# A change to a kernel

A Trainium2 kernel in raw Bass. Each change is traced through the code before it is run; then its result is given, and at the end why.

## The inputs

From the reference program:

~~~python
kernel_name = 'mk_gnn_preln_d1_gnn_r32_4738a3'
~~~

The reference program's inputs, by name, type and shape:

~~~text
x: float32 [3125, 128]
src: int32 [103125]
dst: int32 [103125]
L0_gnn_W_in: float32 [128, 256]
L0_gnn_b_in: float32 [256]
L0_gnn_router_W: float32 [3, 512, 8]
L0_gnn_router_b: float32 [3, 8]
L0_gnn_weak_W: float32 [3, 4, 256, 256]
L0_gnn_weak_b: float32 [3, 4, 256]
L0_gnn_strong_W1: float32 [3, 4, 256, 512]
L0_gnn_strong_b1: float32 [3, 4, 512]
L0_gnn_strong_W2: float32 [3, 4, 512, 256]
L0_gnn_strong_b2: float32 [3, 4, 256]
L0_gnn_conf_W: float32 [3, 256, 1]
L0_gnn_conf_b: float32 [3, 1]
L0_gnn_W_out: float32 [256, 128]
L0_gnn_b_out: float32 [128]
~~~

## The kernel

This version passes the check below. Parts that the changes do not touch are left out, as marked.

~~~python
import concourse.bass as bass
from concourse import mybir
from contextlib import ExitStack
F32 = mybir.dt.float32
F32R = mybir.dt.float32r
BF16 = mybir.dt.bfloat16
F16 = mybir.dt.float16
I32 = mybir.dt.int32
U32 = mybir.dt.uint32
ACT = mybir.ActivationFunctionType
ALU = mybir.AluOpType
AX = mybir.AxisListType
P = 128
EPS = 1e-5
def gnn_program(nc, x, edges, dst, w_in, b_in, route_w, route_b, pieces, weak_b, b1, b2, w_out, b_out, out):
    N, IN = x.shape
    E = edges.shape[0]
    LAYERS, _, KR, NE1 = route_w.shape
    NE = NE1 - 1
    NWEAK = weak_b.shape[1]
    NSTRONG = NE - NWEAK
    WQ = pieces.shape[1]
    KH = KR // 2
    H = KH * P
    KF = b1.shape[2] // NSTRONG
    OUT = w_out.shape[2]
    NB = (N + P - 1) // P
    LROWS = N - (NB - 1) * P
    WIN = 16
    CH = 5
    PCH = 2
    CAP = CH * P
    GROUPS = (N + WIN - 1) // WIN
    GP = P // WIN
    GBODY = 2 * GP
    SLOTS = GBODY * CH
    MW = NB * WIN
# ... lines 38 to 49 stand in the diff
    starts_dram = nc.dram_tensor("starts_scratch", (2 * P,), I32)
    at_upper_dram = nc.dram_tensor("at_upper_scratch", (NB, P, NB * P), BF16)
    slot_x = nc.dram_tensor("slot_inputs", (XROWS, H), F32)
    slot_y = nc.dram_tensor("slot_results", (YROWS, H), F32)
    with ExitStack() as ctx:
        def sb(name, shape, dt, c=ctx):
            return c.enter_context(nc.sbuf_tensor(name, list(shape), dt))
        def sem(name):
            return ctx.enter_context(nc.semaphore(name))
        h_hi = sb("h_hi", [P, NB, H], F32R)
        h_lo = sb("h_lo", [P, NB, H], F32R)
        h_logits = sb("h_logits", [P, NB, NE1], F32)
        rdeg = sb("rdeg", [P, NB], F32)
        route_sb = sb("route_sb", [P, LAYERS, KR, NE1], F32)
        route_b_sb = sb("route_b_sb", [1, LAYERS, NE1], F32)
# ... lines 65 to 69 left out
        region_0 = sb("region_0", [P, NE], F32)
# ... lines 71 to 73 left out
        bank = [ctx.enter_context(nc.psum_tensor(f"bank{i}", [P, 512], F32)) for i in range(8)]
        held = sem("held")
        def hold(eng, s, value):
            eng.wait_ge(s, value)
            eng.sem_inc(held, 1)
# ... lines 79 to 84 left out
        def parts_of_block(dve, b, u):
# ... lines 86 to 88 left out
            nc.vector.tensor_tensor(lo, h_new[:, u], hi, ALU.subtract).then_inc(parts_done, 1)
        def keep_block(act, n, b, u, logits=True):
# ... lines 91 to 94 left out
            if logits:
                hold(act, hl_done, n + 3)
                nc.scalar.activation(h_logits[:, bass.ds(b, 1)].rearrange("p o e -> p (o e)"),
                                     bank[4 + u][:, 0:NE1], ACT.Copy).then_inc(hl_kept, 1)
# ... lines 99 to 114 left out
        with ExitStack() as c1:
# ... lines 116 to 143 left out
            ed = sb1("ed", [P, 2, SLOTS, 2], I32)
# ... lines 145 to 148 left out
            col = sb1("col", [P, SLOTS], F32)
# ... lines 150 to 168 left out
            y_ready = sem("y_ready")
# ... lines 170 to 179 left out
            ed_in = [sem("ed_in0"), sem("ed_in1")]
            keys_ready = sem("keys_ready")
# ... lines 182 to 188 left out
            piece_free = sem("piece_free")
# ... lines 190 to 194 left out
            BODIES = TRIPS
            @block.sync
            def _(sp):
                sp.dma_start(x_all[:, 0:NB - 1], x[0:(NB - 1) * P, :].rearrange("(b p) f -> p b f", p=P)).then_inc(x_in, 16)
                sp.wait_ge(s_zero, 1)
                sp.dma_start(x_all[0:LROWS, NB - 1], x[(NB - 1) * P:N, :]).then_inc(x_in, 16)
# ... lines 201 to 204 left out
                sp.dma_start(b_in_sb[:], b_in.rearrange("(o f) -> o f", o=1).to_broadcast([P, H])).then_inc(s_wait, 16)
# ... lines 206 to 214 left out
                def fetch(b, par, count):
                    hold(sp, keys_ready, b + 1)
                    with sp.Fori(0, count) as g:
                        first = sp.value_load(start_row[0:1, bass.ds(b * GBODY + g, 1)], min_val=0, max_val=E - CAP)
                        sp.dma_start(ed[:, par, bass.ds(g * CH, CH), :],
                                     edges[bass.ds(first, CAP), :].rearrange("(p k) two -> p k two", k=CH)
                                     ).then_inc(ed_in[par], 16)
                def store(k, slot, uses):
                    hold(sp, rdeg_ready, k + 3)
                    sp.dma_start(at_dram[bass.ds(k, 1)].rearrange("o p c -> p (o c)"),
                                 piece[:, slot].rearrange("p s d -> p (s d)")).then_inc(at_stored[slot], 16)
# ... lines 226 to 239 stand in the diff
                    if par == 0:
                        sp.wait_ge(ed_in[0], 16 * GBODY * (BODIES // 2))
                        fetch(BODIES, 0, LASTG)
                store(NB - 1, 0, BODIES + 1)
            @block.gpsimd
            def _(pool):
# ... lines 246 to 265 left out
                nc.gpsimd.affine_select(out=identf[:], in_=identf[:], compare_op=ALU.not_equal, fill=1.0,
                                        base=0, pattern=[[-1, P]], channel_multiplier=1)
                nc.gpsimd.affine_select(out=before_b[:], in_=before_b[:], compare_op=ALU.is_gt, fill=0.0,
                                        base=0, pattern=[[1, P]], channel_multiplier=-1)
                pool.drain().then_inc(s_const, 1)
                pool.wait_ge(idx_ready, 1)
                for k in range(2):
                    nc.gpsimd.indirect_dma_start(
                        out=rows_i[:, k, :], out_offset=None, in_=dst.rearrange("(p k) -> p k", p=ROWS),
                        in_offset=bass.IndirectOffsetOnAxis(ap=row_idx[:, k:k + 1], axis=0),
                        bounds_check=ROWS - 1, oob_is_err=False).then_inc(rows_in[k], 16)
# ... lines 277 to 292 left out
            def _(act):
                act.sem_inc(win_evac, 4)
                act.sem_inc(hT_ready, 2)
                act.sem_inc(hl_kept, 2)
                act.sem_inc(h0_ready, 2)
                act.wait_ge(s_const, 1)
                act.wait_ge(var_ready, 1)
                nc.scalar.activation(std[:], mv[:, :, 1], ACT.Sqrt, bias=epsc[:, 0:1]).then_inc(std_ready, 1)
                def relu(b):
                    act.wait_ge(yT_done, b + 1)
                    act.wait_ge(proj_done, b + 1)
                    nc.scalar.activation(h0[:, b % 2], bank[b % 2][:, 0:P], ACT.Relu).then_inc(h0_ready, 1)
# ... lines 305 to 309 left out
                def evacuate(n, gi, slot):
                    act.wait_ge(win_done, n + 5)
                    nc.scalar.activation(piece[:, slot, :, (gi % GP) * WIN:(gi % GP + 1) * WIN],
                                         bank[gi % 4][:, 0:MW].rearrange("p (s d) -> p s d", d=WIN),
                                         ACT.Copy).then_inc(win_evac, 1)
# ... lines 315 to 327 stand in the diff
                act.wait_ge(s_cleared, 4 * BODIES * 16)
            @block.vector
            def _(dve):
                dve.sem_inc(keys_ready, 2)
                dve.sem_inc(rdeg_ready, 2)
# ... lines 333 to 347 left out
                nc.vector.tensor_scalar(row_idx[:], full_rows[:], float(ROWS - 1), None, ALU.min).then_inc(idx_ready, 1)
# ... lines 349 to 351 left out
                for b in range(NB):
                    nc.vector.tensor_scalar(x_all[:, b, :], x_all[:, b, :], mv[:, b, 0:1], rstd[:, b:b + 1],
                                            ALU.subtract, ALU.mult).then_inc(y_ready, 1)
# ... lines 355 to 363 left out
                nc.vector.tensor_scalar(start_i[:], start_f[:], float(E - CAP), None, ALU.min).then_inc(start_ready, 1)
# ... lines 365 to 372 left out
                def keys(b, par, n):
# ... lines 374 to 386 left out
                    dve.drain().then_inc(keys_ready, 1)
# ... lines 388 to 402 left out
                def reciprocal_degree(k, slot):
# ... lines 404 to 406 left out
                    nc.vector.reciprocal(rdeg[:, bass.ds(k, 1)], rdeg[:, bass.ds(k, 1)]).then_inc(rdeg_ready, 1)
                with dve.Fori(0, BODIES // 2) as i:
                    for par in range(2):
                        dve.wait_ge(ed_in[par], 16 * GBODY * (i + 1))
# ... lines 411 to 416 left out
                dve.wait_ge(ed_in[0], 16 * (GBODY * (BODIES // 2) + LASTG))
# ... lines 418 to 426 left out
            def _(pe):
                pe.sem_inc(win_done, 4)
                pe.sem_inc(proj_done, 2)
                pe.sem_inc(hT_done, 2)
                pe.sem_inc(hl_done, 2)
                pe.sem_inc(deg_done, 2)
# ... lines 433 to 438 left out
                def transpose_x(b):
                    pe.wait_ge(y_ready, b + 1)
# ... lines 441 to 486 left out
        with ExitStack() as cg:
# ... lines 488 to 522 left out
            def _(sp):
# ... lines 524 to 526 left out
                with sp.Else():
                    sp.dma_start(g_ed[:], edges.rearrange("(p k) two -> p k two", p=ROWS)).then_inc(g_in, 16)
                    sp.sem_inc(g_free, 1)
                    with sp.Fori(0, NB) as b:
# ... lines 531 to 536 left out
                        sp.sem_inc(g_free, 1)
# ... lines 538 to 551 left out
            def _(dve):
# ... lines 553 to 555 left out
                with dve.Else():
                    dve.sem_inc(g_taken, 1)
                    dve.wait_ge(g_const, 1)
                    dve.wait_ge(g_in, 16)
                    src, to = g_ed[:, :, 0], g_ed[:, :, 1]
# ... lines 561 to 601 left out
            def _(pe):
# ... lines 603 to 605 left out
                with pe.Else():
                    pe.sem_inc(g_mult, 1)
# ... lines 608 to 614 left out
                    with pe.Fori(0, NB) as b:
                        hold(pe, g_taken, b + 1)
                        edge_of_block(True)
                        with pe.Fori(0, NCH) as c:
# ... lines 619 to 621 left out
                                nc.tensor.matmul(bank[j][:, 0:w], g_hot_s[:], g_hot_m[:, 512 * j:512 * j + w],
                                                 start=False, stop=False, skip_group_check=True)
                            nc.tensor.matmul(bank[BANKS][:, 0:1], g_hot_d[:], onesb[0:ROWS, 0:1], start=False, stop=False,
# ... lines 625 to 635 stand in the diff
        GFIRST, GOTHER = (NB - 1) // GOT + 1, (NB - 1) // GOT
        FIRST, SECOND = TRIPS + 1, TRIPS
        SC = 5
        assert NB % SC == 0
        def join(eng, n):
            eng.drain().then_inc(phase_end, 1)
# ... lines 642 to 653 stand in the diff
                for v in range(GOT):
                    collect(pool, y_got, l, GOT * i + v, v)
            collect(pool, y_got, l, NB - 1, 0, LROWS)
        def combine(dve, y_got, l, b, v, i, rows=P):
            n = NB * (l + 1) + b
            R = slice(0, rows)
            hold(dve, got[v], 32 * ((GOTHER if v else GFIRST) * l + i + 1))
            hold(dve, hT_done, n + 1)
            for k, part in enumerate((h_hi, h_lo)):
                nc.vector.scalar_tensor_tensor(y_got[R, v, k], y_got[R, v, k], g_all[R, bass.ds(b, 1), k],
                                               part[R, bass.ds(b, 1)].rearrange("p o f -> p (o f)"), ALU.mult, ALU.add)
            dve.drain()
            nc.vector.tensor_tensor(h_new[R, v % 2], y_got[R, v, 0], y_got[R, v, 1], ALU.add).then_inc(new_ready, 1)
        def in_pairs(eng, step):
            with eng.Fori(0, TRIPS) as i:
                for u in range(2):
                    step(2 * i + u, u, i)
            step(NB - 1, 0, TRIPS)
        with ExitStack() as c2:
            def sb2(name, shape, dt):
                return sb(name, shape, dt, c2)
# ... lines 675 to 687 stand in the diff
            stage = stage_f[:].rearrange("p (u f) -> p u f", u=2)
            x_rows = stage_f[:, 0:2 * H].rearrange("p (s f) -> p s f", s=2)
            v = stage_f[:, 2 * H:2 * H + 2 * TOK].rearrange("p (u n) -> p u n", u=2)
            w_hi = sb2("w_hi", [P, WQ, 512], F32R)
            w_lo = sb2("w_lo", [P, WQ, 512], F32R)
            bias = sb2("bias", [P, NE, H], F32)
            b1_sb = sb2("b1_sb", [P, NSTRONG * KF], F32)
            lg = sb2("lg", [P, NE1], F32)
            top = sb2("top", [P, 8], F32)
            idx = sb2("idx", [P, 8], U32)
# ... lines 698 to 709 left out
            slot_now = sb2("slot_now", [P, 2, 2], U32)
# ... lines 711 to 713 left out
            shift = sb2("shift", [P, NE], F32)
            taken = sb2("taken", [P, NE], F32)
            taken_i = sb2("taken_i", [P, NE], I32)
# ... lines 717 to 720 left out
            plan = sb2("plan", [1, 4 * NE], I32)
            zeroed = sem("zeroed")
# ... lines 723 to 731 left out
            agg_ready = sem("agg_ready")
            agg_free = sem("agg_free")
# ... lines 734 to 746 left out
            xl_ready = sem("xl_ready")
            unit_done = sem("unit_done")
            hi_ready = sem("hi_ready")
# ... lines 750 to 774 stand in the diff
                    join(eng, 3 * l + 1)
                    phase_b(l, False)
                    join(eng, 3 * l + 2)
                    phase_c(l)
                    join(eng, 3 * l + 3)
                phase_a(LAYERS - 1)
                join(eng, 3 * LAYERS - 2)
                phase_b(LAYERS - 1, True)
            assert TRIPS - 1 == 1 + WQ // 2
            def blocks_of_a(eng, step):
                step(0, 0, 0, None, 0)
                step(0, 1, 1, None, 1)
                with eng.Fori(1, TRIPS - 1) as i:
                    step(i, 2 * i, 0, 2 * i - 2, None)
                    step(i, 2 * i + 1, 1, 2 * i - 1, None)
                step(TRIPS - 1, NB - 3, 0, None, None)
                step(TRIPS - 1, NB - 2, 1, None, None)
                step(TRIPS, NB - 1, 0, None, NB - 1)
            def uses(l, b_turn, u):
                return (SECOND if u else FIRST) * l + b_turn
            @block.sync
            def _(sp):
# ... lines 797 to 813 left out
                def phase_a(l):
# ... lines 815 to 818 left out
                    def fast(i, b, u, q, end):
                        if end not in (0, 1):
                            load(b, u, uses(l, i, u))
# ... lines 822 to 833 left out
                def phase_b(l, last):
                    def rows(X, first):
                        hold(sp, xT_done, X + 1)
                        sp.dma_start(x_rows[:], slot_x[bass.ds(first, TOK), :].rearrange("(s p) f -> p s f", p=P)
# ... lines 838 to 875 stand in the diff
                act.sem_inc(aT_ready, 2)
# ... lines 877 to 887 stand in the diff
                        nc.scalar.activation(w_hi[:, bass.ds(q, 1)].rearrange("p o f -> p (o f)"), stage[:, u],
                                             ACT.Copy).then_inc(w_hi_done, 1)
                    def convert(m, u, use, upper=False):
                        hold(act, at_in[u], 16 * (use + 1))
                        hold(act, pass_done, m + 1)
                        at = at_in_sb[:, u].rearrange("p s d -> p (s d)")
                        if upper:
                            at = at.bitcast(BF16)
                        for c in range(NB // SC):
                            cols = slice(c * SC * P, (c + 1) * SC * P)
                            last = nc.scalar.activation(at_r[:, u].rearrange("p s d -> p (s d)")[:, cols], at[:, cols],
                                                        ACT.Copy)
                            last.then_inc(at_ready, 1)
                        act.drain().then_inc(at_used[u], 1)
                    def transposed(b, u):
                        hold(act, aT_done, NB * l + b + 1)
                        nc.scalar.activation(aT[:, u].rearrange("p k n -> p (k n)"), bank[2 + u][:, 0:H], ACT.Copy
# ... lines 905 to 908 left out
                    def fast(i, b, u, q, end):
# ... lines 910 to 913 left out
                        if end != NB - 1:
                            convert(NB * l + b + 1, 1 - u, uses(l, i + u, 1 - u))
                        if end != 0:
                            exponentials(b - 1)
                    def general(i, b, u, q, end):
                        n = NB * l + b
                        convert(2 * n, 0, n)
                        convert(2 * n + 1, 1, n, upper=True)
# ... lines 922 to 926 left out
                    with act.If(slow == 0):
                        convert(NB * l, 0, uses(l, 0, 0))
                        blocks_of_a(act, fast)
                    with act.Else():
                        blocks_of_a(act, general)
                    act.nop()
# ... lines 933 to 963 stand in the diff
            @block.vector
            def _(dve):
                dve.sem_inc(combined, GOT)
                dve.sem_inc(w_split, 2)
                dve.sem_inc(agg_ready, 2)
                dve.sem_inc(lg_taken, 1)
                dve.sem_inc(lo_ready, 2)
                dve.sem_inc(y_ready, 2)
                dve.wait_ge(zeroed, 1)
                def phase_a(l):
                    nc.vector.tensor_copy(next_slot[:], region_0[:])
                    dve.drain()
                    def weights(u, q):
                        hold(dve, w_hi_done, WQ * l + q + 1)
                        at = bass.ds(q, 1)
                        nc.vector.tensor_tensor(w_lo[:, at].rearrange("p o f -> p (o f)"), stage[:, u],
                                                w_hi[:, at].rearrange("p o f -> p (o f)"), ALU.subtract).then_inc(w_split, 1)
                    def mean(b, u):
# ... lines 982 to 988 stand in the diff
                        dve.wait_ge(lg_done, n + 1)
                        nc.vector.tensor_tensor(lg[:], bank[4][:, 0:NE1],
                                                h_logits[:, bass.ds(b, 1)].rearrange("p o e -> p (o e)"), ALU.add
# ... lines 992 to 994 left out
                        nc.vector.tensor_scalar(dz[:, 1:2], lg[:, NE:NE1], -1.0, None, ALU.mult)
                        dve.drain()
                        nc.vector.max_index(idx[:], top[:], lg[:, 0:NE])
                        nc.vector.tensor_tensor(dz[:, 0:1], top[:, 1:2], top[:, 0:1], ALU.subtract)
# ... lines 999 to 1007 left out
                        R = slice(0, LROWS if last else P)
                        nc.vector.tensor_tensor(member[R], hots[R, 0], hots[R, 1], ALU.add).then_inc(member_ready, 1)
                    def place(b, u):
                        n = NB * l + b
                        hold(dve, ex_ready, n + 1)
                        nc.vector.tensor_scalar(den[:], ex[:], 1.0, None, ALU.add)
# ... lines 1014 to 1016 left out
                        nc.vector.tensor_tensor(gt[:, 0:1], rec[:, 0:1], rec[:, 1:2], ALU.mult)
                        hold(dve, rank_done, n + 1)
                        nc.vector.tensor_tensor(pos[:], bank[5][:, 0:NE], next_slot[:], ALU.add)
                        dve.drain()
                        nc.vector.tensor_tensor(gt[:, 1:2], gt[:, 0:1], ex[:, 0:1], ALU.mult)
                        nc.vector.tensor_tensor(prod[:], hots[:], pos[:].unsqueeze(1).to_broadcast([P, 2, NE]), ALU.mult)
                        nc.vector.tensor_tensor(next_slot[:], bank[5][:, NE:2 * NE], next_slot[:], ALU.add)
                        dve.drain()
# ... lines 1025 to 1030 stand in the diff
                    def step(i, b, u, q, end):
                        mean(b, u)
                        if q is not None:
                            weights(u, q)
                        if end != 0:
                            place(b - 1, 1 - u)
                        choose(b, end == NB - 1)
                    blocks_of_a(dve, step)
# ... lines 1039 to 1047 stand in the diff
                    nc.vector.tensor_copy(sums[0][:, NE:2 * NE], plan_f[:, 0:NE])
                    dve.drain()
                    for k, step_ in enumerate((1, 2, 4)):
                        a, b = sums[k % 2], sums[(k + 1) % 2]
                        nc.vector.tensor_tensor(b[:, NE:2 * NE], a[:, NE:2 * NE], a[:, NE - step_:2 * NE - step_], ALU.add)
                        dve.drain()
                    s = sums[1]
                    nc.vector.tensor_scalar(plan_f[:, NE:2 * NE], s[:, NE - 1:2 * NE - 1], tiles_before[:, 0:1], None, ALU.add)
# ... lines 1056 to 1062 stand in the diff
                    nc.vector.tensor_tensor(tiles_before[:], tiles_before[:], s[:, 2 * NE - 1:2 * NE], ALU.add)
                    dve.drain()
                    nc.vector.tensor_copy(plan[:], plan_f[0:1, :])
# ... lines 1066 to 1068 left out
                    nc.vector.tensor_tensor(moved[:], moved[:], shift[:].unsqueeze(1).to_broadcast([P, 2 * NB, NE]), ALU.mult)
                    dve.drain()
                    nc.vector.tensor_reduce(idx_all[:], moved[:], AX.X, ALU.add)
# ... lines 1072 to 1101 stand in the diff
                        combine(dve, y_got, l, b, v, i, rows)
                        dve.drain().then_inc(combined, 1)
                        parts_of_block(dve, b, v % 2)
                    with dve.Fori(0, (NB - 1) // GOT) as i:
                        for v in range(GOT):
                            step(GOT * i + v, v, i)
                    step(NB - 1, 0, (NB - 1) // GOT, LROWS)
                layers(phase_a, phase_b, phase_c, dve)
            @block.tensor
            def _(pe):
                slow = pe.value_load(slow_flag[0:1, 0:1], min_val=0, max_val=1)
                pe.sem_inc(pass_done, 2)
                pe.sem_inc(xT_done, 1)
                def phase_a(l):
# ... lines 1116 to 1137 left out
                    def aggregate(i, b, u, end, both):
# ... lines 1139 to 1156 left out
                        pe.sem_inc(agg_done, 1)
# ... lines 1158 to 1161 left out
                    pe.nop()
                    ranks(NB - 2)
                    transpose_mean(NB - 1, 0)
# ... lines 1165 to 1186 stand in the diff
                                last.then_inc(y_done, 1)
                            return
# ... lines 1189 to 1201 stand in the diff
                                if s == 0:
                                    hold(pe, lo_ready, KF * S + f + 3)
                                q = NWEAK + KH * NSTRONG + (e - NWEAK) * (KF // 2) + f // 2
                                cols = slice((f % 2) * H, (f % 2 + 1) * H)
                                for j, (a, w) in enumerate(((act_hi, w_hi), (act_lo, w_hi), (act_hi, w_lo))):
                                    last = nc.tensor.matmul(bank[3 + s][:, 0:H], a[:, f, s * P:(s + 1) * P],
# ... lines 1208 to 1214 stand in the diff
                        n = NB * (l + 1) + b
                        transpose_block(pe, n, u)
                        logits_of_block(pe, n, u, l + 1)
                    in_pairs(pe, step)
                layers(phase_a, phase_b, phase_c, pe)
        with ExitStack() as c3:
            L = LAYERS - 1
            x_all = sb("x_out", [P, NB, OUT], F32, c3)
            y_got = sb("y_got", [P, GOT, 2, H], F32, c3)
            w_out_sb = sb("w_out_sb", [P, KH, OUT], F32, c3)
# ... lines 1225 to 1233 left out
            def _(sp):
                sp.dma_start(x_all[:, 0:NB - 1], x[0:(NB - 1) * P, :].rearrange("(b p) f -> p b f", p=P)).then_inc(o_in, 16)
                sp.dma_start(x_all[0:LROWS, NB - 1], x[(NB - 1) * P:N, :]).then_inc(o_in, 16)
# ... lines 1237 to 1243 left out
                sp.dma_start(out[(NB - 1) * P:N, :], x_all[0:LROWS, NB - 1]).then_inc(o_stored, 16)
# ... lines 1245 to 1258 left out
            def _(dve):
                dve.sem_inc(o_ready, 2)
# ... lines 1261 to 1265 left out
                def finish(b, u, rows=P):
                    hold(dve, o_done, b + 1)
                    at = x_all[0:rows, bass.ds(b, 1)].rearrange("p o f -> p (o f)")
                    nc.vector.tensor_tensor(at, at, bank[4 + u][0:rows, 0:OUT], ALU.add).then_inc(o_ready, 1)
# ... lines 1270 to 1296 left out
def kernel(**inputs):
# ... lines 1298 to 1301 left out
    L, NS, H, F = a["strong_W1"].shape
    NW = a["weak_W"].shape[1]
    NE = NW + NS
# ... lines 1305 to 1308 left out
    first = a["strong_W1"].reshape(L, NS * 2, P, F)
# ... lines 1310 to 1332 left out
~~~

## The check

Each version is built for the chip and then run in the instruction-level simulator with its race detector on. The run must end, and the outputs must be finite and agree with the reference within bounds. A version can fail by a data race, a semaphore race, a deadlock, NaN or inf, wrong values, a read of memory that it has not written, or a refusal by the build. The simulator fills memory that was never written with NaN and refuses most reads of bytes that still belong to an earlier tile.

## Change 1, to the kernel above

~~~diff
--- before.py
+++ after.py
@@ -38,12 +38,13 @@
     ROWS = 125
     ROWLEN = E // ROWS
     TOK = 2 * P
-    REGION = -(-N // TOK) * TOK
+    PAIR = 2 * TOK
+    REGION = -(-N // PAIR) * PAIR
     TRIPS = (NB - 1) // 2
     XR = -(-(NE * REGION + TOK) // (2 * TRIPS * P))
     XROWS = XR * 2 * TRIPS * P
-    LTILES = 2 * N // TOK + NE
-    YR = -(-(LTILES + 1) * TOK // (2 * TRIPS * P))
+    LPAIRS = (2 * N + NE * (PAIR - 1)) // PAIR
+    YR = -(-(LPAIRS * PAIR + TOK) // (2 * TRIPS * P))
     YROWS = YR * 2 * TRIPS * P
     assert ROWS * ROWLEN == E and NB % 2 == 1 and KH == 2 and WQ <= 2 * TRIPS and WQ % 2 == 0
     at_dram = nc.dram_tensor("at_scratch", (NB, P, NB * P), F16)
@@ -226,14 +227,14 @@
                     hold(sp, at_stored[slot], 16 * uses)
                     sp.sem_inc(piece_free, 1)
                 sp.sem_inc(piece_free, 2)
-                fetch(0, 0, GBODY)
-                fetch(1, 1, GBODY)
+                fetch(0, 0, GBODY // 2)
+                fetch(1, 1, GBODY // 2)
                 with sp.Fori(0, BODIES // 2 - 1) as i:
                     for par in range(2):
                         store(4 * i + 2 * par, 0, 2 * i + par + 1)
                         store(4 * i + 2 * par + 1, 1, 2 * i + par + 1)
                         hold(sp, ed_in[par], 16 * GBODY * (i + 1))
-                        fetch(2 * i + 2 + par, par, GBODY)
+                        fetch(2 * i + 2 + par, par, GBODY // 2)
                 for par in range(2):
                     store(NB - 5 + 2 * par, 0, BODIES - 1 + par)
                     store(NB - 4 + 2 * par, 1, BODIES - 1 + par)
@@ -315,13 +316,31 @@
                 def clear(slots, per, k):
                     act.dma_start(slots[bass.ds(k * per * P, per * P), :].rearrange("(p r) f -> p r f", p=P),
                                   zero[:].unsqueeze(1).to_broadcast([P, per, H])).then_inc(s_cleared, 16)
-                with act.Fori(0, BODIES) as i:
+                def fetch(b, par, g):
+                    first = act.value_load(start_row[0:1, bass.ds(b * GBODY + g, 1)], min_val=0, max_val=E - CAP)
+                    act.dma_start(ed[:, par, g * CH:(g + 1) * CH, :],
+                                  edges[bass.ds(first, CAP), :].rearrange("(p k) two -> p k two", k=CH)
+                                  ).then_inc(ed_in[par], 16)
+                act.wait_ge(start_in, 16)
+                for par in range(2):
+                    for g in range(GBODY // 2, GBODY):
+                        fetch(par, par, g)
+                def turn(b, par, more):
+                    if more:
+                        hold(act, keys_ready, b + 3)
                     for k in range(2):
-                        clear(slot_x, XR, 2 * i + k)
-                        clear(slot_y, YR, 2 * i + k)
-                        act.wait_ge(piece_free, 2 * i + k + 1)
+                        clear(slot_x, XR, 2 * b + k)
+                        clear(slot_y, YR, 2 * b + k)
+                        act.wait_ge(piece_free, 2 * b + k + 1)
                         for gi in range(GP):
-                            evacuate((2 * i + k) * GP + gi, gi, k)
+                            if more and gi % 2:
+                                fetch(b + 2, par, GBODY // 2 + (k * GP + gi) // 2)
+                            evacuate((2 * b + k) * GP + gi, gi, k)
+                with act.Fori(0, BODIES // 2 - 1) as i:
+                    for par in range(2):
+                        turn(2 * i + par, par, True)
+                for par in range(2):
+                    turn(BODIES - 2 + par, par, False)
                 act.wait_ge(piece_free, NB)
                 for gi in range(LASTG):
                     evacuate(2 * BODIES * GP + gi, gi, 0)
@@ -625,11 +644,12 @@
                                              skip_group_check=True).then_inc(g_mult, 1)
                         edge_of_block(False).then_inc(g_sum, 1)
                 pe.nop()
+        slot_here = sem("slot_here")
         combined = sem("combined")
         phase_end = sem("phase_end")
         g_all = sb("g_all", [P, NB, 2], F32)
         slots_all = sb("slots_all", [P, 2 * NB], U32)
-        slot_get = sb("slot_get", [P, 2, 2], U32)
+        slot_get = sb("slot_get", [P, 4, 2], U32)
         GOT = 4
         assert (NB - 1) % GOT == 0
         got = [sem(f"got{i}") for i in range(GOT)]
@@ -642,12 +662,12 @@
             hold(eng, phase_end, 5 * n)
         def collect(pool, y_got, l, b, v, rows=P):
             hold(pool, combined, NB * l + b + 1)
-            nc.gpsimd.tensor_copy(slot_get[:, v % 2], slots_all[:, bass.ds(2 * b, 2)])
-            pool.drain()
+            nc.gpsimd.tensor_copy(slot_get[:, v], slots_all[:, bass.ds(2 * b, 2)]).then_inc(slot_here, 1)
+            hold(pool, slot_here, NB * l + b + 1)
             for k in range(2):
                 nc.gpsimd.indirect_dma_start(
                     out=y_got[0:rows, v, k], out_offset=None, in_=slot_y[:],
-                    in_offset=bass.IndirectOffsetOnAxis(ap=slot_get[0:rows, v % 2, k:k + 1], axis=0),
+                    in_offset=bass.IndirectOffsetOnAxis(ap=slot_get[0:rows, v, k:k + 1], axis=0),
                     bounds_check=YROWS - 1, oob_is_err=False).then_inc(got[v], 16)
         def collect_all(pool, y_got, l):
             with pool.Fori(0, (NB - 1) // GOT) as i:
@@ -675,13 +695,15 @@
             at_in_sb = sb2("at_in_sb", [P, 2, NB, P], F16)
             shared = sb2("shared", [P, 2 * NB * P], F32R)
             at_r = shared[:].rearrange("p (u s d) -> p u s d", u=2, d=P)
-            x_hi = shared[:, 0:KH * TOK].rearrange("p (k n) -> p k n", k=KH)
-            x_lo = shared[:, KH * TOK:2 * KH * TOK].rearrange("p (k n) -> p k n", k=KH)
-            act_hi = shared[:, 2 * KH * TOK:2 * KH * TOK + KF * TOK].rearrange("p (k n) -> p k n", k=KF)
-            act_lo = shared[:, (2 * KH + KF) * TOK:(2 * KH + KF) * TOK + KF * TOK].rearrange("p (k n) -> p k n", k=KF)
+            parts = shared[:, 0:4 * KH * TOK].rearrange("p (u h k n) -> p u h k n", u=2, h=2, k=KH)
+            x_hi, x_lo = parts[:, :, 0], parts[:, :, 1]
+            acts = shared[:, 4 * KH * TOK:4 * KH * TOK + 2 * KF * TOK].rearrange("p (h k n) -> p h k n", h=2, k=KF)
+            act_hi, act_lo = acts[:, 0], acts[:, 1]
             pool_f = sb2("phase_buffer", [P, 8 * H], F32)
             agg = pool_f[:, 0:2 * H].rearrange("p (u f) -> p u f", u=2)
             aT = pool_f[:, 2 * H:4 * H].rearrange("p (u k n) -> p u k n", u=2, k=KH)
+            AGG = 4
+            agg_out = pool_f[:, 4 * H:8 * H].rearrange("p (u f) -> p u f", u=AGG)
             y_sb = pool_f[:, 4 * H:8 * H].rearrange("p (u s f) -> p u s f", u=2, s=2)
             y_got = pool_f[:].rearrange("p (u k f) -> p u k f", u=GOT, k=2)
             stage_f = sb2("stage", [P, 2 * 512], F32)
@@ -750,25 +772,27 @@
             lo_ready = sem("lo_ready")
             y_done = sem("y_done")
             y_ready = sem("y_ready2")
-            y_out = sem("y_out")
+            y_out = [sem("y_out0"), sem("y_out1")]
+            x_bank = (0, 7)
             unit_bank = (1, 2, 5, 6)
             block = c2.enter_context(nc.Block())
             def each_expert(eng, tile, last=None):
-                def planned(k, e):
-                    return eng.value_load(plan[0:1, k * NE + e:k * NE + e + 1], min_val=0, max_val=LAYERS * LTILES)
+                def planned(k, e, most):
+                    return eng.value_load(plan[0:1, k * NE + e:k * NE + e + 1], min_val=0, max_val=most)
                 for e in range(NE):
-                    count = eng.value_load(plan[0:1, e:e + 1], min_val=1, max_val=REGION // TOK)
-                    base = planned(1, e)
-                    sbase = planned(2, e) if e >= NWEAK else 0
-                    lbase = eng.value_load(plan[0:1, 3 * NE + e:3 * NE + e + 1], min_val=0, max_val=LTILES - 1)
+                    count = eng.value_load(plan[0:1, e:e + 1], min_val=1, max_val=REGION // PAIR)
+                    base = planned(1, e, LAYERS * LPAIRS)
+                    sbase = planned(2, e, LAYERS * LPAIRS) if e >= NWEAK else 0
+                    lbase = planned(3, e, LPAIRS - 1)
                     with eng.Fori(0, count) as t:
-                        Y = nc.s_assert_within(lbase + t, 0, LTILES - 1, skip_runtime_bounds_check_because=
-                                               "the layer's tiles are at most LTILES")
-                        tile(e, t, base + t, sbase + t, Y)
+                        Y = nc.s_assert_within(lbase + t, 0, LPAIRS - 1, skip_runtime_bounds_check_because=
+                                               "the layer's pairs are at most LPAIRS")
+                        for p in range(2):
+                            tile(e, t, p, 2 * (base + t) + p, 2 * (sbase + t) + p, base + t, Y)
                 if last is not None:
                     last(base + count)
             def first_tile(eng):
-                return eng.value_load(plan[0:1, NE:NE + 1], min_val=0, max_val=LAYERS * LTILES)
+                return 2 * eng.value_load(plan[0:1, NE:NE + 1], min_val=0, max_val=LAYERS * LPAIRS)
             def layers(phase_a, phase_b, phase_c, eng):
                 with eng.Fori(0, LAYERS - 1) as l:
                     phase_a(l)
@@ -838,38 +862,51 @@
                                      ).then_inc(x_in2, 16)
                     if not last:
                         load_first(l + 1)
-                    each_expert(sp, lambda e, t, G, S, Y: rows(G + l, t * TOK + REGION * e),
-                                lambda G: rows(G + l, XROWS - TOK))
+                    each_expert(sp, lambda e, t, p, G, S, pair, Y: rows(G + l, t * PAIR + (REGION * e + p * TOK)),
+                                lambda pairs: rows(2 * pairs + l, XROWS - TOK))
                 load_first(0)
                 layers(phase_a, phase_b, lambda l: None, sp)
             @block.gpsimd
             def _(pool):
-                pool.sem_inc(agg_free, 2)
+                pool.sem_inc(agg_free, AGG)
                 nc.gpsimd.memset(pool_f[:], 0.0)
                 for t in (sums[0], sums[1], tiles_before, strong_shift, plan_f):
                     nc.gpsimd.memset(t[:], 0.0)
                 pool.drain().then_inc(zeroed, 1)
+                for p in range(2):
+                    nc.gpsimd.dma_start(slot_y[YROWS - (2 - p) * P:YROWS - (1 - p) * P, :], y_sb[:, p, 0]
+                                        ).then_inc(y_out[p], 16)
+                    pool.wait_ge(y_out[p], 16)
                 def phase_a(l):
                     nc.gpsimd.dma_start(bias[:, 0:NWEAK, :], weak_b[bass.ds(l, 1)].to_broadcast([P, NWEAK, H])
                                         ).then_inc(small_in, 16)
                     nc.gpsimd.dma_start(bias[:, NWEAK:NE, :], b2[bass.ds(l, 1)].to_broadcast([P, NSTRONG, H])
                                         ).then_inc(small_in, 16)
                     nc.gpsimd.dma_start(b1_sb[:], b1[bass.ds(l, 1)].rearrange("o p u -> p (o u)")).then_inc(small_in, 16)
-                    def scatter(b, u, uses, rows=P):
+                    def scatter(b, v, rows=P):
                         n = NB * l + b
                         hold(pool, slot_ready, n + 1)
                         for k in range(2):
                             nc.gpsimd.indirect_dma_start(
-                                out=slot_x[:], out_offset=bass.IndirectOffsetOnAxis(ap=slot_now[0:rows, u, k:k + 1], axis=0),
-                                in_=agg[0:rows, u], in_offset=None, bounds_check=XROWS - 1, oob_is_err=False
+                                out=slot_x[:], out_offset=bass.IndirectOffsetOnAxis(ap=slot_now[0:rows, v % 2, k:k + 1], axis=0),
+                                in_=agg_out[0:rows, v], in_offset=None, bounds_check=XROWS - 1, oob_is_err=False
                                 ).then_inc(scattered, 16)
                         hold(pool, scattered, 32 * (n + 1))
                         pool.sem_inc(agg_free, 1)
-                    with pool.Fori(0, TRIPS) as i:
-                        for u in range(2):
-                            scatter(2 * i + u, u, i)
-                    scatter(NB - 1, 0, TRIPS, LROWS)
-                layers(phase_a, lambda l, last: None, lambda l: collect_all(pool, y_got, l), pool)
+                    with pool.Fori(0, (NB - 1) // AGG) as i:
+                        for v in range(AGG):
+                            scatter(AGG * i + v, v)
+                    scatter(NB - 1, 0, LROWS)
+                def phase_b(l, last):
+                    def store(e, t, p, G, S, pair, Y):
+                        hold(pool, y_ready, 2 * G + 4)
+                        nc.gpsimd.dma_start(slot_y[bass.ds(Y * PAIR + p * TOK, TOK), :].rearrange("(s p) f -> p s f", p=P),
+                                            y_sb[:, p]).then_inc(y_out[p], 16)
+                    def stored(pairs):
+                        for p in range(2):
+                            hold(pool, y_out[p], 16 * (pairs + 1))
+                    each_expert(pool, store, stored)
+                layers(phase_a, phase_b, lambda l: collect_all(pool, y_got, l), pool)
             @block.scalar
             def _(act):
                 slow = act.value_load(slow_flag[0:1, 0:1], min_val=0, max_val=1)
@@ -877,11 +914,6 @@
                 act.sem_inc(hi_ready, KF)
                 for u in range(2):
                     act.sem_inc(at_used[u], 1)
-                act.wait_ge(zeroed, 1)
-                for u in range(2):
-                    act.dma_start(slot_y[YROWS - TOK:YROWS, :].rearrange("(s p) f -> p s f", p=P), y_sb[:, u]
-                                  ).then_inc(y_out, 16)
-                    act.wait_ge(y_out, 16 * (u + 1))
                 def phase_a(l):
                     def weights(i, u, q):
                         hold(act, w_in_[u], 16 * (WQ // 2 * l + i))
@@ -933,31 +965,26 @@
                     transposed(NB - 1, 0)
                     exponentials(NB - 1)
                 def phase_b(l, last):
-                    def upper(X):
+                    def upper(X, p):
                         act.wait_ge(xT_done, X + 2)
-                        nc.scalar.activation(x_hi[:].rearrange("p k n -> p (k n)"), bank[0][:], ACT.Copy
+                        nc.scalar.activation(x_hi[:, p].rearrange("p k n -> p (k n)"), bank[x_bank[p]][:], ACT.Copy
                                              ).then_inc(xh_ready, 1)
-                    def tile(e, t, G, S, Y):
-                        X = G + l
+                    def tile(e, t, p, G, S, pair, Y):
                         if e < NWEAK:
-                            hold(act, y_done, 2 * G + 2)
-                        else:
-                            for f in range(KF):
-                                hold(act, unit_done, KF * S + f + 1)
-                                act.wait_ge(lo_ready, KF * S + f + 1)
-                                src = bank[unit_bank[f]][:, 0:TOK]
-                                col = (e - NWEAK) * KF + f
-                                nc.scalar.activation(v[:, f % 2], src, ACT.Relu, bias=b1_sb[:, col:col + 1])
-                                nc.scalar.activation(act_hi[:, f], src, ACT.Relu, bias=b1_sb[:, col:col + 1])
-                                act.drain().then_inc(hi_ready, 1)
-                        upper(X + 1)
-                        hold(act, y_ready, 2 * G + 4)
-                        hold(act, y_out, 16 * (G + 2))
-                        act.dma_start(slot_y[bass.ds(Y * TOK, TOK), :].rearrange("(s p) f -> p s f", p=P),
-                                      y_sb[:, bass.ds(G % 2, 1)].rearrange("p o s f -> p (o s) f")).then_inc(y_out, 16)
+                            upper(G + l + 1, 1 - p)
+                            return
+                        for f in range(KF):
+                            hold(act, unit_done, KF * S + f + 1)
+                            act.wait_ge(lo_ready, KF * S + f + 1)
+                            src = bank[unit_bank[f]][:, 0:TOK]
+                            col = (e - NWEAK) * KF + f
+                            nc.scalar.activation(v[:, f % 2], src, ACT.Relu, bias=b1_sb[:, col:col + 1])
+                            nc.scalar.activation(act_hi[:, f], src, ACT.Relu, bias=b1_sb[:, col:col + 1]
+                                                 ).then_inc(hi_ready, 1)
+                        upper(G + l + 1, 1 - p)
                     hold(act, small_in, 48 * (l + 1))
-                    upper(first_tile(act) + l)
-                    each_expert(act, tile, lambda G: hold(act, y_out, 16 * (G + 2)))
+                    upper(first_tile(act) + l, 0)
+                    each_expert(act, tile)
                 def phase_c(l):
                     in_pairs(act, lambda b, u, uses: keep_block(act, NB * (l + 1) + b, b, u))
                 layers(phase_a, phase_b, phase_c, act)
@@ -982,7 +1009,9 @@
                         n = NB * l + b
                         hold(dve, agg_done, n + 1)
                         hold(dve, agg_free, n + 1)
-                        nc.vector.tensor_scalar(agg[:, u], bank[u][:, 0:H], rdeg[:, bass.ds(b, 1)], None, ALU.mult
+                        nc.vector.tensor_scalar(agg[:, u], bank[u][:, 0:H], rdeg[:, bass.ds(b, 1)], None, ALU.mult)
+                        nc.vector.tensor_scalar(agg_out[:, bass.ds(b % AGG, 1)].rearrange("p o f -> p (o f)"),
+                                                bank[u][:, 0:H], rdeg[:, bass.ds(b, 1)], None, ALU.mult
                                                 ).then_inc(agg_ready, 1)
                     def choose(b, last=False):
                         n = NB * l + b
@@ -1025,6 +1054,7 @@
                         nc.vector.tensor_reduce(slot_f[:], prod[:], AX.X, ALU.add)
                         nc.vector.tensor_copy(g_all[:, bass.ds(b, 1)].rearrange("p o k -> p (o k)"), gt[:])
                         dve.drain()
+                        hold(dve, agg_free, n + AGG - 1)
                         nc.vector.tensor_copy(slot_now[:, u], slot_f[:])
                         nc.vector.tensor_copy(slots_f[:, bass.ds(2 * b, 2)], slot_f[:])
                         dve.drain().then_inc(slot_ready, 1)
@@ -1039,9 +1069,9 @@
                     place(NB - 1, 0)
                     nc.vector.tensor_tensor(taken[:], next_slot[:], region_0[:], ALU.subtract)
                     dve.drain()
-                    nc.vector.tensor_scalar(taken_i[:], taken[:], float(TOK - 1), None, ALU.add)
-                    dve.drain()
-                    nc.vector.tensor_scalar(taken_i[:], taken_i[:], TOK.bit_length() - 1, None, ALU.logical_shift_right)
+                    nc.vector.tensor_scalar(taken_i[:], taken[:], float(PAIR - 1), None, ALU.add)
+                    dve.drain()
+                    nc.vector.tensor_scalar(taken_i[:], taken_i[:], PAIR.bit_length() - 1, None, ALU.logical_shift_right)
                     dve.drain()
                     nc.vector.tensor_scalar(plan_f[:, 0:NE], taken_i[:], 1.0, None, ALU.max)
                     dve.drain()
@@ -1056,7 +1086,7 @@
                     nc.vector.tensor_tensor(strong_shift[:], strong_shift[:], s[:, NE + NWEAK - 1:NE + NWEAK], ALU.add)
                     dve.drain()
                     nc.vector.tensor_copy(plan_f[:, 3 * NE:4 * NE], s[:, NE - 1:2 * NE - 1])
-                    nc.vector.scalar_tensor_tensor(shift[:], s[:, NE - 1:2 * NE - 1], float(TOK), region_0[:],
+                    nc.vector.scalar_tensor_tensor(shift[:], s[:, NE - 1:2 * NE - 1], float(PAIR), region_0[:],
                                                    ALU.mult, ALU.subtract)
                     nc.vector.tensor_scalar(plan_f[:, 2 * NE + NWEAK:3 * NE], plan_f[:, NE + NWEAK:2 * NE],
                                             strong_shift[:, 0:1], None, ALU.subtract)
@@ -1072,30 +1102,30 @@
                     dve.drain()
                     nc.vector.tensor_tensor(slots_all[:], slots_f[:], idx_all[:], ALU.add)
                 def phase_b(l, last):
-                    def lower(X):
+                    def lower(X, p):
                         hold(dve, xh_ready, X + 1)
-                        nc.vector.tensor_tensor(x_lo[:].rearrange("p k n -> p (k n)"), bank[0][:],
-                                                x_hi[:].rearrange("p k n -> p (k n)"), ALU.subtract).then_inc(xl_ready, 1)
-                    def results(e, G):
-                        hold(dve, y_out, 16 * (G + 1))
+                        nc.vector.tensor_tensor(x_lo[:, p].rearrange("p k n -> p (k n)"), bank[x_bank[p]][:],
+                                                x_hi[:, p].rearrange("p k n -> p (k n)"), ALU.subtract
+                                                ).then_inc(xl_ready, 1)
+                    def results(e, G, p, pair):
+                        hold(dve, y_out[p], 16 * (pair + 1))
                         for s in range(2):
-                            y = y_sb[:, bass.ds(G % 2, 1), s].rearrange("p o f -> p (o f)")
                             hold(dve, y_done, 2 * G + s + 1)
-                            i = nc.vector.tensor_tensor(y, bank[3 + s][:, 0:H], bias[:, e], ALU.add)
+                            i = nc.vector.tensor_tensor(y_sb[:, p, s], bank[3 + s][:, 0:H], bias[:, e], ALU.add)
                             if e < NWEAK:
                                 dve.drain()
-                                i = nc.vector.tensor_scalar(y, y, 0.0, None, ALU.max)
+                                i = nc.vector.tensor_scalar(y_sb[:, p, s], y_sb[:, p, s], 0.0, None, ALU.max)
                             i.then_inc(y_ready, 1)
-                    def tile(e, t, G, S, Y):
+                    def tile(e, t, p, G, S, pair, Y):
                         if e >= NWEAK:
                             for f in range(KF):
                                 hold(dve, hi_ready, KF * S + f + KF + 1)
                                 nc.vector.tensor_tensor(act_lo[:, f], v[:, f % 2], act_hi[:, f], ALU.subtract
                                                         ).then_inc(lo_ready, 1)
-                        lower(G + l + 1)
-                        results(e, G)
+                        lower(G + l + 1, 1 - p)
+                        results(e, G, p, pair)
                     hold(dve, small_in, 48 * (l + 1))
-                    lower(first_tile(dve) + l)
+                    lower(first_tile(dve) + l, 0)
                     each_expert(dve, tile)
                 def phase_c(l):
                     def step(b, v, i, rows=P):
@@ -1165,22 +1195,22 @@
                     logits(NB - 1, 0)
                     ranks(NB - 1)
                 def phase_b(l, last):
-                    def transposes(X):
+                    def transposes(X, p):
                         hold(pe, x_in2, 16 * (X + 1))
                         for k in range(KH):
                             for s in range(2):
-                                last = nc.tensor.transpose(bank[0][:, k * TOK + s * P:k * TOK + (s + 1) * P],
+                                last = nc.tensor.transpose(bank[x_bank[p]][:, k * TOK + s * P:k * TOK + (s + 1) * P],
                                                            x_rows[:, s, k * P:(k + 1) * P], identf[:])
                         last.then_inc(xT_done, 1)
-                    def tile(e, t, G, S, Y):
+                    def tile(e, t, p, G, S, pair, Y):
                         X = G + l
                         pe.wait_ge(xl_ready, X + 1)
                         if e < NWEAK:
-                            transposes(X + 1)
+                            transposes(X + 1, 1 - p)
                             for s in range(2):
                                 hold(pe, y_ready, 2 * G + s + 1)
                                 terms = [(a, w, k) for k in range(KH)
-                                         for a, w in ((x_hi, w_hi), (x_hi, w_lo), (x_lo, w_hi))]
+                                         for a, w in ((x_hi[:, p], w_hi), (x_hi[:, p], w_lo), (x_lo[:, p], w_hi))]
                                 for j, (a, w, k) in enumerate(terms):
                                     last = nc.tensor.matmul(bank[3 + s][:, 0:H], a[:, k, s * P:(s + 1) * P],
                                                             w[:, e, k * H:(k + 1) * H], start=(j == 0), stop=(j == 5))
@@ -1189,13 +1219,13 @@
                         for f in range(KF):
                             hold(pe, hi_ready, KF * S + f + 1)
                             terms = [(w, a, k) for k in range(KH)
-                                     for w, a in ((w_hi, x_hi), (w_hi, x_lo), (w_lo, x_hi))]
+                                     for w, a in ((w_hi, x_hi[:, p]), (w_hi, x_lo[:, p]), (w_lo, x_hi[:, p]))]
                             for j, (w, a, k) in enumerate(terms):
                                 last = nc.tensor.matmul(bank[unit_bank[f]][:, 0:TOK],
                                                         w[:, NWEAK + KH * (e - NWEAK) + k, f * P:(f + 1) * P],
                                                         a[:, k, :], start=(j == 0), stop=(j == 5))
                             last.then_inc(unit_done, 1)
-                        transposes(X + 1)
+                        transposes(X + 1, 1 - p)
                         for s in range(2):
                             hold(pe, y_ready, 2 * G + s + 1)
                             for f in range(KF):
@@ -1208,7 +1238,7 @@
                                                             w[:, q, cols], start=(f + j == 0),
                                                             stop=(f == KF - 1 and j == 2))
                             last.then_inc(y_done, 1)
-                    transposes(first_tile(pe) + l)
+                    transposes(first_tile(pe) + l, 0)
                     each_expert(pe, tile)
                 def phase_c(l):
                     def step(b, u, uses):
~~~

### Trace

1. The diff, hunk by hunk.
 - Sizes: `PAIR` = 512 rows; `REGION`, `LPAIRS`, `YR` change, so `slot_x` and `slot_y` change shape.
 - Phase 1 sync: `fetch` covers `GBODY // 2` groups.
 - Phase 1 scalar: fetches the other half into `ed`, incrementing `ed_in[par]`; waits on `start_in` and `keys_ready`.
 - `slot_get` has 4 slots; `slot_here` replaces a drain in `collect`.
 - `shared` is recut into double-buffered `x_hi`/`x_lo` and single `act_hi`/`act_lo`; `agg_out` is a new view of `pool_f[:, 4*H:8*H]`.
 - `y_out` becomes two semaphores; `x_bank = (0, 7)`; `each_expert` walks pairs.
 - gpsimd: `agg_free` starts at 4; the initial `slot_y` stores and the phase-b stores move here; scatter reads `agg_out`.
 - scalar: `wait_ge(zeroed)` and the stores leave; `hi_ready` sits on the second activation.
 - vector: `mean` writes `agg` and `agg_out`; `place` gains an `agg_free` hold; shift and plan use `PAIR`; `lower`/`results` are per p.
 - tensor: transposes alternate between banks 0 and 7.

2. Sizes. `NB % 5 == 0`, `(NB - 1) % 4 == 0` and `TRIPS - 1 == 1 + WQ // 2` admit NB = 25, TRIPS = 12, WQ = 20. `GP` = 8, `GBODY` = 16. Results fill at most `LPAIRS * PAIR` rows, and `YR` adds 256 more for the zero rows at the end. The dummy tile at `XROWS - TOK` lies past `NE * REGION`. These are consistent.

3. Are all 16 groups of `ed` fetched once? Sync does g = 0..7. The first scalar fetches do g = 8..15. In `turn`, k = 0 with gi = 1, 3, 5, 7 gives 8..11, and k = 1 gives (9..15)//2 = 4..7, hence 12..15. Reuse: `hold(act, keys_ready, b + 3)` before fetching body b + 2 matches sync's `b' + 1` with b' = b + 2; keys_ready starts at 2, so keys 0..b are done. The last True turn is b = BODIES − 3, fetching BODIES − 1, and the tail body stays with sync. Closed. The line that first raises `start_in` is left out.

4. Could that hold stall? Keys b need `ed_in` for body b, fetched by scalar in turn b − 2 and by sync after storing body b − 2. Sync's store of body b − 1 follows evacuations of turn b − 1. No cycle shows in the printed lines. `ed_in` increments for the next use begin only after keys of the previous one, so the count has one meaning.

5. `collect`: `hold(pool, slot_here, NB * l + b + 1)` waits for exactly this copy. Slot v is rewritten only after `combined` (started at 4) reaches n + 1, so block n − 4 was combined, and that waited for `got[v]`. The index read is finished by then.

6. Phase-b tile X, parity p. Tensor waits `xl_ready >= X + 1`, then transposes X + 1 into the other bank. That bank held X − 1, already read by `upper` and `lower`. `upper(X + 1)` overwrites `x_hi[:, 1 - p]`, last read by tile X − 1; it waits for the transposes of X + 1, issued after those matmuls, and the Trainium skill states that matmuls start and complete in program order. The scalar wait on `y_done` that went was for the single buffer. Units use banks 1, 2, 5, 6 and results 3, 4, so 0 and 7 are free. The dummy tile lands on p = 0, and the next layer's rewrite comes after the joins.

7. `y_out[p]`: 16 from the initial store, so pair 0 passes `16 * (pair + 1)` = 16; pair 1 needs 32, after pair 0's store. Pool's `y_ready` wait of 2G + 4 equals 2 + 2(G + 1). `stored` drains both before the join. Closed.

8. `hi_ready` on the second activation: does it cover `v`? The two run on one engine whose queue the Trainium skill calls strict FIFO, and the increment fires on the second's completion. It carries a small residual doubt, as the earlier code used a drain; the same applies to `agg` before `agg_out` in `mean`.

9. `agg[:, u]` reuse, now that `agg_free` starts at 4. `mean(b)` follows `choose(b - 1)` on vector, which did `wait_ge(lg_done, ...)` for block b − 1, so the transposes of b − 2 are complete. `agg_out[b % 4]` reuse: `hold(dve, agg_free, n + 1)` demands n − 3 scatters, so block n − 4 is out. `slot_now`: n + 3 demands n − 1 scatters, so block n − 2 is out. Steady state holds; block 24 in slot 0 and the next layer's block 0 are separated by joins.

10. The first use of `agg_out`. Its bytes are those of `y_sb`: slot 0 is `pool_f[:, 4H:5H]` = `y_sb[:, 0, 0]`, and slot 2 is `pool_f[:, 6H:7H]` = `y_sb[:, 1, 0]`. Who else touches those at the start? Pool runs `sem_inc(agg_free, AGG)`, memsets, `pool.drain().then_inc(zeroed, 1)`, and only then `nc.gpsimd.dma_start(slot_y[...], y_sb[:, p, 0])`, with a wait on `y_out[p]` by pool itself.

11. Does vector wait for those DMAs? Its prologue waits `zeroed >= 1`, raised before either DMA is issued. `mean(0)` waits `agg_done >= 1` and `agg_free >= 1`; the latter is already 4. `agg_done` comes from tensor, fed by `convert` and sync loads, and scalar no longer waits even for `zeroed`. `mean(2)` needs `agg_free >= 3`, also met by the initial 4; `place(0)` needs 3 and `place(1)` needs 4, likewise. So DMA reads of `pool_f[4H:5H]` and `[6H:7H]` and vector writes of the same bytes have no ordering edge.

12. Could another edge supply it? After `zeroed`, pool's increments are `y_out`, `small_in`, `scattered` and further `agg_free`. `y_out` is waited on by vector only in `results`; `small_in` in phase b; `scattered` by pool; the fifth `agg_free` is first needed by `mean(4)`, or by `place(2)`, which runs after `mean(2)`. Some waits on tensor, sync and scalar in phase a are left out, but the printed uses give those semaphores no role there. In the earlier version the same early read of `y_sb` was harmless, since phase a touched only `pool_f[0:4H]`.

13. Remaining: the removed scalar wait on `zeroed` is covered for `aT`, since its chain passes through vector's `agg_ready`. `shared` holds 2048 + 2048 of 6400 columns. `PAIR.bit_length() - 1` is 9, correct for 512.

14. Weighing: the initial `slot_y` stores read `y_sb` while vector's `mean(0)` and `mean(2)` may write the aliased `agg_out`, and only `zeroed`, raised too early, lies between them. In time the DMAs probably finish first, so values would likely be right, but a detector going by order should report it in layer 0. The drains replaced by a later increment are a lesser doubt of the same class. The forecast is a data race.

Verdict before the run: it fails with a data race (chance of passing: 21 in 100).

### Result

The version failed with a data race.

~~~text
RaceCondition: Single-core race (core 0)
WRITE(phase_buffer) without proper synchronization with prior op READ(phase_buffer) that updates y_out0 to 16, but this WRITE only waited on y_out0 >= 0. The prior op is SDMA packets on SWDGE queue 0 (qPoolDynamic) engines 0,1,2,3,4,5,6,7,8,9,10,11,12,13,14,15 (#2 on engine 0).
Prior Instruction I-5085 :  PL DMACopy out=[dt.float32@slot_results_set+3080192:[[256, 128], [1, 256]]] in=[dt.float32@phase_buffer_set+1024:[[2048, 128], [1, 256]]] queue=qPoolDynamic mode=Copy oob_is_err=True cce_op=AluOpType.bypass single_packet=False ant_dge_precooked=False  update:S[y_out0]+=16
Current Instruction I-9066 : DVE TensorScalarPtr out=[dt.float32@phase_buffer_set+1024:[[2048, 128], [1, 256]]] in=[dt.float32@bank0_set:[[512, 128], [1, 256]], dt.float32@rdeg_set:[[25, 128], [1, 1]]] op0=AluOpType.mult reverse0=False op1=AluOpType.bypass reverse1=False apply_transpose=False is_tensor_scalar_addr=False is_scalar_tensor_tensor=False is_tensor_tensor_scan=False negate_second_output=False  update:S[agg_ready]++1
~~~

## Trying a fix

Steps 10 and 11 found it: I-5085 is the first `slot_y` store (`y_out0`, 16), and I-9066 is `mean`'s write of `agg_out` (`agg_ready`), both at `phase_buffer` offset 1024 = 4 * H. `zeroed` has to rise after both stores complete, which covers slots 0 and 2.

~~~diff
--- before.py
+++ after.py
@@ -873,9 +873,10 @@
                 for t in (sums[0], sums[1], tiles_before, strong_shift, plan_f):
                     nc.gpsimd.memset(t[:], 0.0)
-                pool.drain().then_inc(zeroed, 1)
+                pool.drain()
                 for p in range(2):
                     nc.gpsimd.dma_start(slot_y[YROWS - (2 - p) * P:YROWS - (1 - p) * P, :], y_sb[:, p, 0]
                                         ).then_inc(y_out[p], 16)
                     pool.wait_ge(y_out[p], 16)
+                pool.drain().then_inc(zeroed, 1)
                 def phase_a(l):
                     nc.gpsimd.dma_start(bias[:, 0:NWEAK, :], weak_b[bass.ds(l, 1)].to_broadcast([P, NWEAK, H])
~~~

Pool waits for 16 on each `y_out[p]` before its second drain raises `zeroed`, and vector waits on `zeroed` before `mean(0)`, so both reads precede every `agg_out` write. The first drain still separates the memsets from the stores. No count changes, and the stores wait for nothing on vector, so no cycle arises. What could remain hidden is the dropped drain before `hi_ready`, or the first write in `mean`, which carries no increment. Chance of passing: 77 in 100.

The patched version passed the check.

The run confirms that vector's existing wait on `zeroed` now covers both initial reads of `y_sb`, and that no later fault shows in the check; the patched version was not run on a chip. The patch cures the fault. It gives up the overlap of these two stores with the work behind `zeroed`. A vector wait on both `y_out[p]` before the first `mean` would be another place. The patch is one hunk, whose two edits were only run together.

## Why change 1 failed

The deciding rule rests on the Trainium skill's DMA page: of the counts that a DMA's own semaphore takes, only the full one says that the DMA is done with its bytes, and an increment raised before the DMA is issued orders nothing against its read. On a chip the DMA could pick up aggregate values for rows meant to be zero, but `collect` never reads those rows (not run).

The kernel before the change was safe because its phase a used only `pool_f[:, 0:4 * H]`, with `y_sb` above it.

The trace in hindsight. The forecast of the trace was right. Steps 10 and 11 decided it: the shared bytes, and `zeroed` "raised before either DMA is issued". The message confirms slot 0, `mean(0)`. The pair with `mean(2)` on `y_sb[:, 1, 0]` is likely but not named; the patched version orders it too.

Step 12 is false in its list "pool's increments are `y_out`, `small_in`, `scattered` and further `agg_free`": `hold` also raises `held`, `collect` raises `slot_here` and `got[v]`, and `join` raises `phase_end`. None orders `mean(0)`, so the finding stands.

Step 14's "the DMAs probably finish first" is a guess: the printed lines let `agg_done` be up already. Steps 11, 12 and 13 lean on left-out lines. Step 8's doubt stays in the patched version, which the check accepted.

To carry over. When a new view aliases a buffer that a DMA reads, check that the new writer waits for that DMA's full completion count, or for an increment ordered after such a wait. An increment that only follows the memset that filled the buffer is not enough.
